# A change to a kernel

A Trainium2 kernel in Tile for eight cores. Each change is traced through the code before it is run; then its result is given, and at the end why.

## The inputs

From the reference program:

~~~python
kernel_name = 'mk_conv_preact_d4_conv_nchw2048_r4_1588b6'
~~~

The reference program's inputs, by name, type and shape, before any split over the cores:

~~~text
x: bfloat16 [4, 512, 16, 32]
L0_conv_gate_w: bfloat16 [8, 512]
L0_conv_w1: bfloat16 [8, 1024, 512]
L0_conv_w2: bfloat16 [8, 512, 1024]
L0_conv_w3: bfloat16 [8, 1024, 512]
L1_conv_w3: bfloat16 [512, 1, 3]
L1_conv_w7: bfloat16 [512, 1, 7]
L1_conv_w15: bfloat16 [512, 1, 15]
L1_conv_w_mix: bfloat16 [32, 96]
L2_conv_w3: bfloat16 [512, 1, 3]
L2_conv_w7: bfloat16 [512, 1, 7]
L2_conv_w15: bfloat16 [512, 1, 15]
L2_conv_w_mix: bfloat16 [32, 96]
L3_conv_w3: bfloat16 [512, 1, 3]
L3_conv_w7: bfloat16 [512, 1, 7]
L3_conv_w15: bfloat16 [512, 1, 15]
L3_conv_w_mix: bfloat16 [32, 96]
~~~

## The kernel

This version passes the check below.

~~~python
import contextlib
import numpy as np
import concourse.bass as bass
from concourse import mybir
from concourse.libnrt import PhysicalAddress, get_dma_mask_from_physical, logical_to_physical_core_id
BF = mybir.dt.bfloat16
F32 = mybir.dt.float32
I32 = mybir.dt.int32
U32 = mybir.dt.uint32
ALU = mybir.AluOpType
ACT = mybir.ActivationFunctionType
AX = mybir.AxisListType
GROUPS = [list(range(8))]
NT = 2048
D = 512
F = 1024
W = 96
TL = 32
HP = TL + 8 * W
TAPS = (3, 7, 15)
JB = (2, 3, 5)
JU = (6, 10, 18)
J4 = (8, 12, 20)
NN = 76
NH = 12
NTOK = 304
def input_shard_spec():
    return {}
def _consts():
    p = np.arange(128)
    cb = np.zeros((128, 512), np.float32)
    cb[:, 0:128] = np.eye(128)
    cb[:, 128:256] = (p[:, None] > p[None, :])
    cb[:, 256:384] = 1.0
    cb[:, 384:512] = p[None, :]
    cf = np.zeros((128, 136), np.float32)
    cf[:, 0:128] = (p[:, None] // 16 == p[None, :] // 16) / 16.0
    cf[:, 128:136] = np.arange(8)[None]
    return cb, cf
def kernel(tc, ins, outs, dbg=None):
    nc = tc.nc
    V, S, PE, GP, SY = nc.vector, nc.scalar, nc.tensor, nc.gpsimd, nc.sync
    xin = ins["x"][:, :, :, :].rearrange("b t h d -> (b t) (h d)")
    cbn, cfn = _consts()
    import ml_dtypes
    btab = nc.inline_tensor(cbn.astype(ml_dtypes.bfloat16), name="btab")
    ftab = nc.inline_tensor(cfn, name="ftab")
    hm = np.ones((8, 128, NN), np.float32)
    hm[0::2, :, 0:NH] = 0.0
    htab = nc.inline_tensor(hm.reshape(8, 128 * NN), name="htab")
    with contextlib.ExitStack() as es:
        cp = es.enter_context(tc.sbuf_pool(name="cp", bufs=1))
        wk = es.enter_context(tc.sbuf_pool(name="wk", bufs=2))
        ps = es.enter_context(tc.psum_pool(name="ps", bufs=2))
        pid_s = SY.partition_id()
        ET = mybir.EngineType
        es.enter_context(tc.manual_schedule(engines={ET.PE, ET.Activation, ET.DVE, ET.Pool, ET.SP}))
        def evac(eng, out, in_):
            (S.copy if eng == "S" else V.tensor_copy)(out=out, in_=in_)
        x_own = cp.tile([128, 3, D], BF, name="x_own")
        SY.dma_start(x_own[:, 1:3, :], xin[bass.ds(pid_s * 256, 256), :].rearrange("(b p) d -> p b d", p=128))
        perm = cp.tile([128, 128], BF, name="perm")
        cb = cp.tile([128, 512], BF, name="cb")
        S.dma_start(cb[:], btab[:, :])
        cf = cp.tile([128, 136], F32, name="cf")
        S.dma_start(cf[:], ftab[:, :])
        gate = cp.tile([8, D], BF, name="gate")
        SY.dma_start(gate[:], ins["L0_conv_gate_w"][:, :])
        ident, tri, ones, iot = (cb[:, 128 * i:128 * i + 128] for i in range(4))
        gsum = cf[:, 0:128]
        iota8 = cf[:, 128:136]
        junk = cp.tile([128, 512], BF, name="junk", tag="Sel")
        V.memset(junk[:], 0.0)
        mhalf = cp.tile([128, 4], F32, name="mhalf")
        V.memset(mhalf[:], -0.5)
        onesn = cp.tile([128, 128], BF, name="onesn")
        GP.memset(onesn[:], 1.0 / 8192.0)
        epst = cp.tile([128, 1], F32, name="epst")
        GP.memset(epst[:], 1e-5)
        actw = wk.tile([128, 1], F32, name="actw")
        S.activation(out=actw[:], in_=mhalf[:, 0:1], func=ACT.Silu)
        w1r = cp.tile([128, 8, D], BF, name="w1r", tag="rawA")
        w32r = cp.tile([128, 2, 4096], BF, name="w32r", tag="rawBC")
        w3r = w32r[:, 0].rearrange("p (b d) -> p b d", b=8)
        w2r = w32r[:, 1].rearrange("p (b f) -> p b f", b=4)
        SY.dma_start(w1r[:], ins["L0_conv_w1"][bass.ds(pid_s, 1), :, :].rearrange("o (b p) d -> p (o b) d", p=128))
        SY.dma_start(w3r, ins["L0_conv_w3"][bass.ds(pid_s, 1), :, :].rearrange("o (b p) d -> p (o b) d", p=128))
        SY.dma_start(x_own[:, 0, :], xin[bass.ds((pid_s * 256 + (NT - 128)) % NT, 128), :])
        wmix = cp.tile([32, 3, 96], BF, name="wmix")
        traw = cp.tile([128, 3, 100], BF, name="traw")
        ROFF = (0, 12, 40)
        SOFF = (0, 24, 64)
        for l in range(3):
            SY.dma_start(wmix[:, l, :], ins[f"L{l+1}_conv_w_mix"][:, :])
            for s, k in enumerate(TAPS):
                SY.dma_start(traw[:, l, ROFF[s]:ROFF[s] + 4 * k].rearrange("p (h k) -> p h k", k=k), ins[f"L{l+1}_conv_w{k}"][:, :, :].rearrange("(h p) o k -> p h (o k)", p=128))
        SY.dma_start(w2r, ins["L0_conv_w2"][bass.ds(pid_s, 1), :, :].rearrange("o (b p) f -> p (o b) f", p=128))
        hmask = cp.tile([128, NN], F32, name="hmask")
        SY.dma_start(hmask[:], htab[bass.ds(pid_s, 1), :].rearrange("o (p f) -> (o p) f", p=128))
        RP = cp.tile([128, 4, 3, 136], BF, name="RP")
        GP.memset(RP[:], 0.0)
        Ts = {}
        TAGS = {(1, 0): "w3T", (1, 1): "w2T", (2, 0): "xs0", (2, 1): "w1T", (2, 2): "rawBC"}
        def t_alloc(l, s):
            T = Ts[l, s] = cp.tile([128, 16, J4[s], 32], BF, name=f"T{l}{s}", tag=TAGS.get((l, s), f"T{l}{s}"))
            GP.memset(T[:, :, 0:2, :], 0.0)
        wup = ps.tile([128, 512], F32, name="wup", tag="Y")
        def warm(n, w=512):
            for _ in range(n):
                PE.matmul(wup[:, 0:w], lhsT=junk[:, 0:128], rhs=junk[:, 0:w], start=True, stop=True)
        for a in range(4):
            V.tensor_copy(out=perm[:, 32 * a:32 * a + 32], in_=cb[:, 32 * (3 - a):32 * (3 - a) + 32])
        warm(8)
        t_alloc(0, 2)
        t_alloc(0, 1)
        gT = cp.tile([128, 4, 8], BF, name="gT")
        sg = cp.tile([128, 8], F32, name="sg")
        mrn = cp.tile([128, 3, 3], F32, name="mrn")
        Mk = cp.tile([128, 3, 8], BF, name="Mk")
        Wg = cp.tile([128, 3, 8], F32, name="Wg")
        def gating(bs, first):
            n = len(bs)
            sl_ = slice(bs[0], bs[0] + n)
            def t(name, shape, dt=F32):
                return wk.tile([128, n] + shape, dt, name=f"{name}{n}", bufs=1)
            if first:
                gtp = ps.tile([128, 4, 8], BF, name="gtp", tag="sm")
                for c in range(4):
                    PE.transpose(gtp[:, c, :], gate[:, 128 * c:128 * c + 128], ident[0:8, 0:8])
            xtp = ps.tile([128, 8, 128], BF, name="xtp", tag="Y")
            for i, b in enumerate(bs):
                for c in range(4):
                    PE.transpose(xtp[:, i * 4 + c, :], x_own[:, b, 128 * c:128 * c + 128], ident)
            if first:
                S.copy(out=gT[:], in_=gtp[:])
                warm(3)
            xT = wk.tile([128, 8, 128], BF, name="xT", bufs=1)
            S.copy(out=xT[:, 0:4 * n, :], in_=xtp[:, 0:4 * n, :])
            st6 = t("st6", [6])
            mv = t("mv", [2])
            for i, b in enumerate(bs):
                V.bn_stats(out=st6[:, i, :], in_=x_own[:, b, :])
                V.bn_aggr(out=mv[:, i, :], in_=st6[:, i, :])
            me = t("me", [2])
            V.tensor_copy(out=me[:, :, 0], in_=mv[:, :, 0])
            V.tensor_tensor(out=me[:, :, 1], in0=mv[:, :, 0], in1=mv[:, :, 0], op=ALU.mult)
            V.tensor_tensor(out=me[:, :, 1], in0=me[:, :, 1], in1=mv[:, :, 1], op=ALU.add)
            yield
            gps = ps.tile([128, 2 * n], F32, name="gps", tag="sm")
            PE.matmul(gps[:], lhsT=gsum, rhs=me[:].rearrange("p b k -> p (b k)"), start=True, stop=True)
            gm = t("gm", [2])
            V.tensor_copy(out=gm[:].rearrange("p b k -> p (b k)"), in_=gps[:])
            var = t("var", [])
            V.tensor_tensor(out=var[:], in0=gm[:, :, 0], in1=gm[:, :, 0], op=ALU.mult)
            V.tensor_scalar(out=mrn[:, sl_, 0], in0=gm[:, :, 0], scalar1=-1.0, scalar2=None, op0=ALU.mult)
            V.scalar_tensor_tensor(out=var[:], in0=gm[:, :, 1], scalar=1e-5, in1=var[:], op0=ALU.add, op1=ALU.subtract)
            GP.tensor_tensor(out=mrn[:, sl_, 1], in0=var[:], in1=mhalf[:, 0:n], op=ALU.pow)
            lg = ps.tile([128, 3, 8], F32, name="lg", tag="sm")
            if first:
                for c in range(4):
                    PE.matmul(lg[:, 2, :], lhsT=ones, rhs=gT[:, c, :], start=(c == 0), stop=(c == 3))
                V.tensor_copy(out=sg[:], in_=lg[:, 2, :])
            for i in range(n):
                for c in range(4):
                    PE.matmul(lg[:, i, :], lhsT=xT[:, i * 4 + c, :], rhs=gT[:, c, :], start=(c == 0), stop=(c == 3))
            m8 = t("m8", [8])
            ix = t("ix", [8], U32)
            lc = t("lc", [8])
            for i, b in enumerate(bs):
                V.scalar_tensor_tensor(out=lc[:, i, :], in0=sg[:], scalar=mrn[:, b, 0:1], in1=lg[:, i, :], op0=ALU.mult, op1=ALU.add)
            for i, b in enumerate(bs):
                V.max(out=m8[:, i, :], in_=lc[:, i, :])
            for i, b in enumerate(bs):
                V.max_index(out=ix[:, i, :], in_max=m8[:, i, :], in_values=lc[:, i, :])
            yield
            ixf = t("ixf", [2])
            V.tensor_copy(out=ixf[:], in_=ix[:, :, 0:2])
            tk = t("tk", [2, 8])
            V.tensor_tensor(out=tk[:], in0=iota8.unsqueeze(1).unsqueeze(1).broadcast_to([128, n, 2, 8]), in1=ixf[:].unsqueeze(3).broadcast_to([128, n, 2, 8]), op=ALU.is_equal)
            V.tensor_tensor(out=Mk[:, sl_, :], in0=tk[:, :, 0, :], in1=tk[:, :, 1, :], op=ALU.add)
            yield
            V.tensor_tensor(out=mrn[:, sl_, 2], in0=mrn[:, sl_, 0], in1=mrn[:, sl_, 1], op=ALU.mult)
            yield
            dd = t("dd", [])
            V.tensor_tensor(out=dd[:], in0=m8[:, :, 0], in1=m8[:, :, 1], op=ALU.subtract)
            V.tensor_tensor(out=dd[:], in0=dd[:], in1=mrn[:, sl_, 1], op=ALU.mult)
            th = t("th", [])
            S.activation(out=th[:], in_=dd[:], func=ACT.Tanh, scale=0.5)
            yield
            gw = t("gw", [2])
            for k in range(2):
                V.tensor_scalar(out=gw[:, :, k], in0=th[:], scalar1=0.5 - k, scalar2=0.5, op0=ALU.mult, op1=ALU.add)
            V.tensor_tensor(out=tk[:], in0=tk[:], in1=gw[:].unsqueeze(3).broadcast_to([128, n, 2, 8]), op=ALU.mult)
            V.tensor_tensor(out=Wg[:, sl_, :], in0=tk[:, :, 0, :], in1=tk[:, :, 1, :], op=ALU.add)
            yield
        w1T = cp.tile([128, 4, F], BF, name="w1T", tag="w1T")
        w3T = cp.tile([128, 4, F], BF, name="w3T", tag="w3T")
        w2T = cp.tile([128, 8, D], BF, name="w2T", tag="w2T")
        def wtile(wr, c2):
            tp = ps.tile([128, 2, 1024], BF, name="tpw", tag="A")
            for c in range(2):
                for fb in range(8):
                    PE.transpose(tp[:, c, 128 * fb:128 * fb + 128], wr[:, fb, 128 * (2 * c2 + c):128 * (2 * c2 + c) + 128], ident)
            return tp
        def wevac(wT, c2, c, tp, eng):
            evac(eng, wT[:, 2 * c2 + c, :], tp[:, c, :])
        def w2piece(i, eng):
            tp = ps.tile([128, 1024], BF, name="tpw2", tag="Y")
            for f in range(2):
                for db in range(4):
                    PE.transpose(tp[:, 512 * f + 128 * db:512 * f + 128 * db + 128], w2r[:, db, 128 * (2 * i + f):128 * (2 * i + f) + 128], ident)
            evac(eng, w2T[:, 2 * i:2 * i + 2, :].rearrange("p f d -> p (f d)"), tp[:])
        G0 = gating([1, 2], True)
        next(G0)
        next(G0)
        tpa = wtile(w1r[:], 0)
        wevac(w1T, 0, 0, tpa, "S")
        wevac(w1T, 0, 1, tpa, "S")
        next(G0)
        SC = ps.tile([128, 3, 8], F32, name="SC", tag="sm")
        PE.matmul(SC[:, 1:3, :], lhsT=tri, rhs=Mk[:, 1:3, :], start=True, stop=False, skip_group_check=True)
        PE.matmul(SC[:, 1, :], lhsT=ones, rhs=Mk[:, 2, :], start=False, stop=True, skip_group_check=True)
        tpb = wtile(w1r[:], 1)
        warm(2)
        sla = wk.tile([128, 2, 8], F32, name="sla", bufs=1)
        V.tensor_scalar(out=sla[:], in0=Mk[:, 1:3, :], scalar1=1000.0, scalar2=float(W - 1 - 1000), op0=ALU.mult, op1=ALU.add)
        next(G0)
        xn0 = cp.tile([128, 2, D], BF, name="xn0")
        def norm0(b):
            V.tensor_scalar(out=xn0[:, b, :], in0=x_own[:, 1 + b, :], scalar1=mrn[:, 1 + b, 1:2], scalar2=mrn[:, 1 + b, 2:3], op0=ALU.mult, op1=ALU.add)
        norm0(0)
        sl2 = wk.tile([128, 16, 2], BF, name="sl2", bufs=1)
        V.tensor_tensor(out=sl2[:], in0=sla[:].rearrange("p b e -> p (b e)").unsqueeze(2).broadcast_to([128, 16, 2]), in1=SC[:, 1:3, :].rearrange("p b e -> p (b e)").unsqueeze(2).broadcast_to([128, 16, 2]), op=ALU.subtract)
        P = cp.tile([128, 2, 8, W], BF, name="P", tag="P")
        for b in range(2):
            V.tensor_tensor(out=P[:, b].rearrange("p e (x y) -> p e x y", y=2),
                            in0=iot[:, 0:W].rearrange("p (x y) -> p x y", y=2).unsqueeze(1).broadcast_to([128, 8, W // 2, 2]),
                            in1=sl2[:, 8 * b:8 * b + 8, :].unsqueeze(2).broadcast_to([128, 8, W // 2, 2]), op=ALU.is_equal)
            if b == 0:
                norm0(1)
        xs = [cp.tile([128, 8, 2, W], BF, name=f"xs{z}", tag=f"xs{z}") for z in range(2)]
        xr = [cp.tile([128, 8, 2, W], BF, name=f"xr{z}", tag=f"xr{z}") for z in range(2)]
        with tc.collective(replica_groups=GROUPS, shared_outs=[xr[0][:], xr[1][:]], sems=2) as cc:
            incs = []
            for z in range(2):
                for ci in range(2):
                    c = 2 * z + ci
                    if ci:
                        dpa = ps.tile([128, 2, 512], F32, name="dpa", tag="A")
                    for eh in range(2):
                        if ci:
                            dpf = dpa[:, eh, 0:4 * W]
                        else:
                            dpf = ps.tile([128, 4 * W], F32, name="dp", tag="Y")[:]
                        for b in range(2):
                            PE.matmul(dpf, lhsT=xn0[:, b, 128 * c:128 * c + 128], rhs=P[:, b, 4 * eh:4 * eh + 4, :].rearrange("p e w -> p (e w)"), start=(b == 0), stop=(b == 1))
                        evac("SV"[eh], xs[z][:, 4 * eh:4 * eh + 4, ci, :], dpf.rearrange("p (e w) -> p e w", w=W))
                incs.append(cc.remote_dma_broadcast_einops(xr[z][:].rearrange("p s c w -> p s (c w)"), xs[z][:].rearrange("p s c w -> p s (c w)"), remote_sem=cc.sems[z], rearrange="R P S F -> S P R F"))
            for z in range(2):
                cc.wait_inc(cc.sems[z], incs[z], acquire=[xr[z][:]])
        for b in range(4):
            for s, K in enumerate(TAPS):
                GP.tensor_copy(out=RP[:, b, :, SOFF[s]:SOFF[s] + 4 * JU[s]].rearrange("p l (h u) -> p l h u", u=JU[s])[:, :, :, b:b + K],
                               in_=traw[:, :, ROFF[s]:ROFF[s] + 4 * K].rearrange("p l (h k) -> p l h k", k=K))
        wevac(w1T, 1, 0, tpb, "S")
        wevac(w1T, 1, 1, tpb, "V")
        for c2 in range(2):
            tpc = wtile(w3r, c2)
            wevac(w3T, c2, 0, tpc, "S")
            wevac(w3T, c2, 1, tpc, "V")
        G1 = gating([0], False)
        next(G1)
        wsel = cp.tile([128, 4, 408, 2], BF, name="wsel")
        def taps(h4):
            tp = ps.tile([128, 512], F32, name="tapp", tag="Y")
            for b in range(4):
                PE.matmul(tp[32 * b:32 * b + 32, 0:408], lhsT=ident[:, 32 * h4:32 * h4 + 32], rhs=RP[:, b].rearrange("p l n -> p (l n)"), start=True, stop=True, skip_group_check=True)
            S.copy(out=wsel[:, h4], in_=tp[:, 0:408].unsqueeze(2).broadcast_to([128, 408, 2]))
        wmT = cp.tile([128, 3, 3, 32], BF, name="wmT")
        mp = ps.tile([128, 9, 32], F32, name="mp", tag="sm")
        for i in range(9):
            for b in range(4):
                PE.matmul(mp[32 * b:32 * b + 32, i, :], lhsT=wmix[:, i // 3, 32 * (i % 3):32 * (i % 3) + 32], rhs=ident[0:32, 0:32], start=(i == 0), stop=(i == 8), skip_group_check=True)
        S.copy(out=wmT[:].rearrange("p l i c -> p (l i) c"), in_=mp[:])
        rel = cp.tile([128, 3, 8], F32, name="rel")
        yr2 = cp.tile([128, 2, 8, 256], BF, name="yr2", tag="rawA")
        yr = [yr2[:, z] for z in range(2)]
        ys = cp.tile([128, 2, 8, 256], BF, name="ys", tag="w1T")
        Sel = cp.tile([128, 8, 4, NN], BF, name="Sel", tag="Sel")
        sTb = {1: cp.tile([128, 8, 128], BF, name="sT1", tag="P"), 2: cp.tile([128, 8, 128], BF, name="sT2", tag="xs1"), 0: cp.tile([128, 8, 128], BF, name="sT0")}
        def sel_build(b, e4):
            for e in range(e4 * 4, e4 * 4 + 4):
                V.tensor_scalar(out=sTb[b][:, e, :], in0=iot, scalar1=rel[:, b, e:e + 1], scalar2=Wg[:, b, e:e + 1], op0=ALU.is_equal, op1=ALU.mult)
        def sel_piece(b, e4, eng):
            tp = ps.tile([128, 4, 128], BF, name="tp", tag="Y")
            for k in range(4):
                PE.transpose(tp[:, k, :], sTb[b][:, e4 * 4 + k, :], ident)
            n0, n1, t0 = (0, NH, 80) if b == 0 else (NH + 32 * (b - 1), NH + 32 * b, 0)
            evac(eng, Sel[:, e4 * 4:e4 * 4 + 4, :, n0:n1], tp[:, :, t0:].rearrange("p e (n a) -> p e a n", a=4))
        t_alloc(0, 0)
        t_alloc(1, 2)
        cch = tc.collective(replica_groups=GROUPS, shared_outs=[yr2[:]], sems=2)
        ccy = cch.__enter__()
        def t_chunks(l, eng, s):
            if (l, s) not in Ts:
                t_alloc(l, s)
            T = Ts[l, s]
            for h in range(16):
                r = (16 * s + h) % 3
                o0 = l * 136 + SOFF[s] + (h // 4) * JU[s]
                eng.tensor_tensor(out=T[:, h, 2:, :].rearrange("p u (x y) -> p u x y", y=2),
                                  in0=wsel[:, h % 4, o0:o0 + JU[s], :].unsqueeze(2).broadcast_to([128, JU[s], 16, 2]),
                                  in1=wmT[:, l, r, :].rearrange("p (x y) -> p x y", y=2).unsqueeze(1).broadcast_to([128, JU[s], 16, 2]), op=ALU.mult)
                yield 0.05 + 0.0176 * JU[s]
        def all_chunks(lst):
            for l, s in lst:
                yield from t_chunks(l, V, s)
        chunks = all_chunks([(0, 2), (0, 1), (0, 0), (1, 2)])
        def fill(us):
            while us > 0:
                c = next(chunks, None)
                if c is None:
                    return
                us -= c
        hT = cp.tile([128, 8, HP], BF, name="hT", tag="hT")
        GP.memset(hT[:, :, 0:TL], 0.0)
        HC = 4 * W
        SB = [(1, 0), (1, 1), (2, 0), (2, 1), (0, 0), (0, 1)]
        def extra(i):
            if i == 0:
                next(G1)
            if i == 1:
                next(G1)
            if i == 2:
                next(G1)
                PE.matmul(SC[:, 0, :], lhsT=tri, rhs=Mk[:, 0, :], start=True, stop=True, skip_group_check=True)
                next(G0)
                next(G1)
            if i == 3:
                for b0, b1, k in ((0, 1, TL - 1), (1, 3, TL + W - 1)):
                    V.tensor_scalar(out=rel[:, b0:b1, :], in0=SC[:, b0:b1, :], scalar1=-1.0, scalar2=float(k), op0=ALU.mult, op1=ALU.add)
                next(G0)
            if i == 4:
                next(G1)
            if i < 4:
                taps(i)
            if 4 <= i < 8:
                w2piece(i - 4, "SV"[i % 2])
            if 7 <= i < 13:
                sel_build(*SB[i - 7])
            if i == 4:
                list(t_chunks(2, GP, 0))
            if i == 8:
                list(t_chunks(2, GP, 2))
            if i in (5, 6, 7):
                fill(0.3)
            if i >= 13:
                fill(0.7)
        for f in range(8):
            for hh in range(2):
                pp = ps.tile([128, 2, 512], F32, name="pp", tag="A")
                for i, wT in enumerate((w1T, w3T)):
                    for c in range(4):
                        PE.matmul(pp[:, i, 0:HC].rearrange("p (s w) -> p s w", w=W), lhsT=wT[:, c, 128 * f:128 * f + 128], rhs=xr[c // 2][:, 4 * hh:4 * hh + 4, c % 2, :], start=(c == 0), stop=(c == 3))
                sl = wk.tile([128, HC], BF, name="sl", bufs=3)
                S.activation(out=sl[:], in_=pp[:, 0, 0:HC], func=ACT.Silu)
                V.tensor_tensor(out=hT[:, f, TL + hh * HC:TL + hh * HC + HC], in0=sl[:], in1=pp[:, 1, 0:HC], op=ALU.mult)
                extra(2 * f + hh)
        if True:
            cc = ccy
            incs = []
            for z in range(2):
                for d2 in range(4):
                    yp = ps.tile([128, 2, 256], F32, name="yp", tag="Y")
                    for k in range(2):
                        d = 2 * d2 + k
                        for f in range(8):
                            PE.matmul(yp[:, k, :], lhsT=hT[:, f, W * d:W * d + 128], rhs=w2T[:, f, 256 * z:256 * z + 256], start=(f == 0), stop=(f == 7))
                    evac("S", ys[:, z, 2 * d2:2 * d2 + 2, :], yp[:])
                    fill(1.6)
                incs.append(cc.remote_dma_broadcast_einops(yr[z], ys[:, z], remote_sem=cc.sems[z], rearrange="R P S F -> S P R F"))
            for z in range(2):
                cc.wait_inc(cc.sems[z], incs[z], acquire=[yr[z]])
        cch.__exit__(None, None, None)
        for i in range(6):
            sel_piece(*SB[i], "SV"[i % 2])
        fill(99)
        list(t_chunks(1, GP, 1))
        list(t_chunks(1, GP, 0))
        list(t_chunks(2, GP, 1))
        S.activation(out=actw[:], in_=hT[:, 7, 0:1], func=ACT.Sqrt, scale=0.0)
        cv5 = cp.tile([128, 5, 16, NN], BF, name="cv5", tag="hT")
        xb = cp.tile([128, 16, NN], BF, name="xb0", tag="P")
        sq = cv5[:, 4]
        stp = ps.tile([128, 2, NN], F32, name="stp", tag="sm")
        def square(xb, h0, h1, n0):
            S.activation(out=sq[:, h0:h1, n0:], in_=xb[:, h0:h1, n0:], func=ACT.Square)
        def stats(stp, xb, h0, h1, n0, first, last):
            for h in range(h0, h1):
                PE.matmul(stp[:, 0, n0:], lhsT=onesn[:], rhs=xb[:, h, n0:], start=(first and h == h0), stop=False, skip_group_check=True)
            for h in range(h0, h1):
                PE.matmul(stp[:, 1, n0:], lhsT=onesn[:], rhs=sq[:, h, n0:], start=False, stop=(last and h == h1 - 1), skip_group_check=True)
        identp = ident.rearrange("p (n a) -> p a n", a=4)
        cpts = []
        for z in range(2):
            cpt = ps.tile([128, 2, 512], F32, name="cpt", tag="A")
            cpts.append(cpt[:, :, 0:NTOK].rearrange("p c (a n) -> p c a n", a=4))
            for ci in range(2):
                cc_ = slice(128 * (2 * z + ci), 128 * (2 * z + ci) + 128)
                PE.matmul(cpts[z][:, ci, :, 0:NH], lhsT=x_own[:, 0, cc_], rhs=identp[:, :, 20:32], start=True, stop=False, skip_group_check=True)
                for b in range(2):
                    PE.matmul(cpts[z][:, ci, :, NH + 32 * b:NH + 32 * b + 32], lhsT=x_own[:, 1 + b, cc_], rhs=identp, start=False, stop=False, skip_group_check=True)
        xnat = cp.tile([128, 4, 4, NN], BF, name="xnat", tag="xr1")
        sqn = sq.rearrange("p (c a) n -> p c a n", a=4)
        for z in range(2):
            for ci in range(2):
                for e in range(8):
                    PE.matmul(cpts[z][:, ci].rearrange("p a n -> p (a n)"), lhsT=yr[z][:, e, 128 * ci:128 * ci + 128], rhs=Sel[:, e].rearrange("p a n -> p (a n)"), start=False, stop=(e == 7), skip_group_check=True)
                evac("SV"[ci], xnat[:, 2 * z + ci], cpts[z][:, ci])
            S.activation(out=sqn[:, 2 * z:2 * z + 2], in_=xnat[:, 2 * z:2 * z + 2], func=ACT.Square)
            for a in range(4):
                for hh in range(4):
                    q = 3 - a
                    evac("V", xb[32 * q:32 * q + 32, 8 * z + hh:8 * z + 8:4, :], xnat[32 * hh:32 * hh + 32, 2 * z:2 * z + 2, a, :])
        for z in range(2):
            for k, src in ((0, xnat), (1, sqn)):
                for ci in range(2):
                    for a in range(4):
                        PE.matmul(stp[:, k, :], lhsT=onesn[:], rhs=src[:, 2 * z + ci, a, :], start=(z + k + ci + a == 0), stop=(z + k + ci + a == 6), skip_group_check=True)
        if dbg is not None:
            SY.dma_start(dbg["x1"][:, :], xb[:].rearrange("p h n -> p (h n)"))
        for l in range(3):
            n0 = 4 * l
            nw = NN - n0
            ng = 19 - l
            red = wk.tile([128, 2, 19], F32, name="red")
            V.tensor_reduce(out=red[:, :, l:], in_=stp[:, :, n0:].rearrange("p k (g f) -> p k g f", f=4), axis=AX.X, op=ALU.add)
            m2 = wk.tile([128, 19], F32, name="m2")
            V.tensor_tensor(out=m2[:, l:], in0=red[:, 0, l:], in1=red[:, 0, l:], op=ALU.mult)
            vv = wk.tile([128, 19], F32, name="vv")
            V.tensor_tensor(out=vv[:, l:], in0=red[:, 1, l:], in1=m2[:, l:], op=ALU.subtract)
            rn = wk.tile([128, 19], F32, name="rn")
            S.activation(out=vv[:, l:], in_=vv[:, l:], func=ACT.Sqrt, bias=epst[:])
            V.reciprocal(out=rn[:, l:], in_=vv[:, l:])
            re = wk.tile([128, 2, 19, 4], BF, name="re")
            V.tensor_tensor(out=re[:, 0, l:, :], in0=hmask[:].rearrange("p (g f) -> p g f", f=4)[:, l:, :], in1=rn[:, l:].unsqueeze(2).broadcast_to([128, ng, 4]), op=ALU.mult)
            V.scalar_tensor_tensor(out=re[:, 1, l:, :], in0=red[:, 0, l:].unsqueeze(2).broadcast_to([128, ng, 4]), scalar=-1.0, in1=re[:, 0, l:, :], op0=ALU.mult, op1=ALU.mult)
            ref = re[:].rearrange("p k g f -> p k (g f)")
            xn = cv5[:, 2 + l % 2]
            for g2 in range(2):
                for k, op in ((0, ALU.mult), (1, ALU.add)):
                    for g in (2 * g2, 2 * g2 + 1):
                        hs = slice(4 * g, 4 * g + 4)
                        V.tensor_tensor(out=xn[:, hs, n0:], in0=(xn if k else xb)[:, hs, n0:], in1=ref[:, k, n0:].unsqueeze(1).broadcast_to([128, 4, nw]), op=op)
            n1 = n0 + 4
            if l < 2:
                xb2 = cv5[:, l]
                stp = ps.tile([128, 2, NN], F32, name="stp", tag="sm")
            else:
                xb2 = cp.tile([128, 16, NN], BF, name="xb3", tag="xr0")[:]
                of = outs[0][:, :, :, :].rearrange("b t h d -> (b t) (h d)").rearrange("(s n a) c -> n s a c", s=8, a=4)
                fo2 = cp.tile([64, 2, 4, 8, 32], BF, name="fo2", tag="Sel")
                fin0 = cp.tile([64, 8, 1024], BF, name="fin0", tag="T01")
                fin1 = cp.tile([64, 8, 1024], BF, name="fin1", tag="w3T")
                fin = [fin0, fin1]
                cco = es.enter_context(tc.collective(replica_groups=GROUPS, shared_outs=[fin0[:], fin1[:]], sems=2))
                def to_tokens(h0, nh, eng):
                    tp = ps.tile([64, 4, 128], F32, name="tpo", tag="Y")
                    for k in range(nh):
                        PE.matmul(tp[:, k, :], lhsT=xb2[:, h0 + k, NH:], rhs=perm[:], start=(k == 0), stop=(k == nh - 1), skip_group_check=True)
                    evac(eng, fo2[:, h0 // 8, :, h0 % 8:h0 % 8 + nh, :], tp[:, 0:nh].rearrange("p h (a d) -> p a h d", a=4))
                def send(z):
                    for arm in tc.SwitchCoreId([ET.Pool], n=256):
                        me = arm.logical % 8
                        phys = [logical_to_physical_core_id(arm.logical - me + r, arm.node_id_4) for r in range(8)]
                        masks = [get_dma_mask_from_physical(p, phys[0]) for p in phys]
                        to = PhysicalAddress.from_phys(phys[0], node_id=arm.node_id_4)
                        if me:
                            cco.remote_dma(fin[z][:, me, :], fo2[:, z].rearrange("p a h d -> p (a h d)"), remote_sem=cco.sems[z], pid=to.pnc, routing_id=to.rid, dma_engine_mask=masks[me])
                        else:
                            cco.wait_entry_barrier(synchronizes=[fin[z][:, 1:, :]])
                            cco.wait_inc(cco.sems[z], sum(bin(m).count("1") for m in masks[1:]), acquire=[fin[z][:, 1:, :]])
            for g in range(4):
                if g % 2 == 0:
                    cv = ps.tile([128, 2, 512], F32, name="cv", tag="A")
                cvg = cv[:, g % 2, 0:4 * NN].rearrange("p (h n) -> p h n", n=NN)
                first = True
                for hh in range(4):
                    if l == 2 and g >= 2 and hh == 1:
                        for h0 in ((0, 4), (8,))[g - 2]:
                            to_tokens(h0, 4, "S")
                        if g == 2:
                            send(0)
                    h = 4 * g + hh
                    o = cvg[:, hh, n1:]
                    for i3 in range(3):
                        i_ = 3 * h + i3
                        s, hs = i_ // 16, i_ % 16
                        J = JB[s]
                        Th = Ts[l, s][:, hs, :, :].rearrange("p u d -> p (u d)")
                        for j in range(J):
                            jj = J - 1 - j
                            rhs = xn[:, hs, n1 - j:NN - j]
                            PE.matmul(o, lhsT=Th[:, 128 * jj:128 * jj + 128], rhs=rhs, start=first, stop=(hh == 3 and i3 == 2 and jj == 0), skip_group_check=True)
                            first = False
                V.tensor_tensor(out=xb2[:, 4 * g:4 * g + 4, n1:], in0=cvg[:, :, n1:], in1=xb[:, 4 * g:4 * g + 4, n1:], op=ALU.add)
                if l == 2 and g == 3:
                    to_tokens(12, 2, "S")
                    to_tokens(14, 2, "V")
                    send(1)
                if l < 2:
                    square(xb2, 4 * g, 4 * g + 4, n1)
                    if g:
                        stats(stp, xb2, 4 * g - 4, 4 * g, n1, g == 1, False)
                    if g == 3:
                        stats(stp, xb2, 12, 16, n1, False, True)
            xb = xb2
            if dbg is not None:
                GP.memset(xb2[:, :, 0:n1], 0.0)
                SY.dma_start(dbg[f"x{l+2}"][:, :], xb2.rearrange("p h n -> p (h n)"))
        for z in range(2):
            with tc.If(pid_s == 0):
                SY.dma_start(of[:, 0, :, 256 * z:256 * z + 256], fo2[:, z].rearrange("p a h d -> p a (h d)"))
                for a in range(4):
                    SY.dma_start(of[:, 1:, a, 256 * z:256 * z + 256], fin[z][:, 1:, 256 * a:256 * a + 256])
~~~

## The check

Each version is built for the chip and then run in the instruction-level simulator with its race detector on. The run must end, and the outputs must be finite and agree with the reference within bounds. A version can fail by a data race, a semaphore race, a deadlock, NaN or inf, wrong values, a read of memory that it has not written, or a refusal by the build. The simulator fills memory that was never written with NaN and refuses most reads of bytes that still belong to an earlier tile. Tile gives a tile its slot at its first write; tiles of one tag take their slots in the order in which the code first writes them, while other ready work may be reordered; a deadlock over slots is found when the kernel is built.

## Change 1, to the kernel above

~~~diff
--- before.py
+++ after.py
@@ -33,7 +33,8 @@
     cb[:, 128:256] = (p[:, None] > p[None, :])
     cb[:, 256:384] = 1.0
     cb[:, 384:512] = p[None, :]
-    cf = np.zeros((128, 136), np.float32)
+    cf = np.zeros((128, 137), np.float32)
+    cf[80:, 136] = 1.0
     cf[:, 0:128] = (p[:, None] // 16 == p[None, :] // 16) / 16.0
     cf[:, 128:136] = np.arange(8)[None]
     return cb, cf
@@ -62,7 +63,7 @@
         perm = cp.tile([128, 128], BF, name="perm")
         cb = cp.tile([128, 512], BF, name="cb")
         S.dma_start(cb[:], btab[:, :])
-        cf = cp.tile([128, 136], F32, name="cf")
+        cf = cp.tile([128, 137], F32, name="cf")
         S.dma_start(cf[:], ftab[:, :])
         gate = cp.tile([8, D], BF, name="gate")
         SY.dma_start(gate[:], ins["L0_conv_gate_w"][:, :])
@@ -283,6 +284,8 @@
                 PE.matmul(mp[32 * b:32 * b + 32, i, :], lhsT=wmix[:, i // 3, 32 * (i % 3):32 * (i % 3) + 32], rhs=ident[0:32, 0:32], start=(i == 0), stop=(i == 8), skip_group_check=True)
         S.copy(out=wmT[:].rearrange("p l i c -> p (l i) c"), in_=mp[:])
         rel = cp.tile([128, 3, 8], F32, name="rel")
+        lred = cp.tile([128, 1], F32, name="lred")
+        full = cp.tile([128, 1], I32, name="full")
         yr2 = cp.tile([128, 2, 8, 256], BF, name="yr2", tag="rawA")
         yr = [yr2[:, z] for z in range(2)]
         ys = cp.tile([128, 2, 8, 256], BF, name="ys", tag="w1T")
@@ -333,6 +336,7 @@
                 next(G1)
             if i == 2:
                 next(G1)
+                V.tensor_scalar(out=Mk[:, 0, :], in0=Mk[:, 0, :], scalar1=cf[:, 136:137], scalar2=None, op0=ALU.mult)
                 PE.matmul(SC[:, 0, :], lhsT=tri, rhs=Mk[:, 0, :], start=True, stop=True, skip_group_check=True)
                 next(G0)
                 next(G1)
@@ -342,6 +346,14 @@
                 next(G0)
             if i == 4:
                 next(G1)
+                late = wk.tile([128, 3, 8], BF, name="late", bufs=1)
+                V.tensor_scalar(out=late[:, 0, :], in0=rel[:, 0, :], scalar1=0.0, scalar2=None, op0=ALU.is_lt)
+                V.tensor_scalar(out=late[:, 1:3, :], in0=rel[:, 1:3, :], scalar1=float(TL), scalar2=None, op0=ALU.is_lt)
+                V.tensor_tensor(out=late[:], in0=late[:], in1=Mk[:], op=ALU.mult)
+                lsum = ps.tile([128, 24], F32, name="lsum", tag="sm")
+                PE.matmul(lsum[:], lhsT=ones, rhs=late[:].rearrange("p b e -> p (b e)"), start=True, stop=True)
+                V.tensor_reduce(out=lred[:], in_=lsum[:], axis=AX.X, op=ALU.add)
+                V.tensor_copy(out=full[:], in_=lred[:])
             if i < 4:
                 taps(i)
             if 4 <= i < 8:
@@ -384,11 +396,51 @@
         cch.__exit__(None, None, None)
         for i in range(6):
             sel_piece(*SB[i], "SV"[i % 2])
+        over = nc.values_load(full[0:1, 0:1], engines=(ET.PE, ET.Activation, ET.DVE, ET.SP), min_val=0, max_val=1 << 20)
+        xd = cp.tile([128, 4, 384], BF, name="xd", tag="w3T")
+        acc = cp.tile([128, 3, D], F32, name="acc", tag="w2T")
+        fb = cp.tile([128, 12, 512], BF, name="fb", tag="hT")
+        with tc.If(over != 0):
+            for b in range(3):
+                V.tensor_scalar(out=fb[:, 0, :], in0=x_own[:, b, :], scalar1=mrn[:, b, 1:2], scalar2=mrn[:, b, 2:3], op0=ALU.mult, op1=ALU.add)
+                tp = ps.tile([128, 4, 128], BF, name="tpd", tag="Y")
+                for c in range(4):
+                    PE.transpose(tp[:, c, :], fb[:, 0, 128 * c:128 * c + 128], ident)
+                S.copy(out=xd[:, :, 128 * b:128 * b + 128], in_=tp[:])
+                V.tensor_copy(out=acc[:, b, :], in_=x_own[:, b, :])
+            for e in range(8):
+                ya = ps.tile([128, 2, 512], F32, name="ya", tag="A")
+                yb = ps.tile([128, 512], F32, name="yb", tag="sm")
+                pp = ps.tile([128, 2, 512], F32, name="ppd", tag="A")
+                for f in range(8):
+                    raw = fb[:, 3 * (f % 2):3 * (f % 2) + 3, :]
+                    wt = fb[:, 6:9, :]
+                    fs = slice(128 * f, 128 * f + 128)
+                    SY.dma_start(raw[:, 0, :], ins["L0_conv_w1"][e, fs, :])
+                    SY.dma_start(raw[:, 1, :], ins["L0_conv_w3"][e, fs, :])
+                    SY.dma_start(raw[:, 2, :].rearrange("p (b f) -> p b f", b=4), ins["L0_conv_w2"][e, :, fs].rearrange("(b p) f -> p b f", p=128))
+                    for k in range(3):
+                        tp = ps.tile([128, 4, 128], BF, name="tpd", tag="Y")
+                        for c in range(4):
+                            PE.transpose(tp[:, c, :], raw[:, k, 128 * c:128 * c + 128], ident)
+                        evac("SVS"[k], wt[:, k, :], tp[:].rearrange("p c f -> p (c f)"))
+                    for k in range(2):
+                        for c in range(4):
+                            PE.matmul(pp[:, k, 0:384], lhsT=wt[:, k, 128 * c:128 * c + 128], rhs=xd[:, c, :], start=(c == 0), stop=(c == 3))
+                    S.activation(out=fb[:, 9, 0:384], in_=pp[:, 0, 0:384], func=ACT.Silu)
+                    V.tensor_tensor(out=fb[:, 10, 0:384], in0=fb[:, 9, 0:384], in1=pp[:, 1, 0:384], op=ALU.mult)
+                    for b in range(3):
+                        PE.matmul(yb[:] if b == 2 else ya[:, b, :], lhsT=fb[:, 10, 128 * b:128 * b + 128], rhs=wt[:, 2, :], start=(f == 0), stop=(f == 7), skip_group_check=True)
+                for b in range(3):
+                    V.scalar_tensor_tensor(out=acc[:, b, :], in0=yb[:] if b == 2 else ya[:, b, :], scalar=Wg[:, b, e:e + 1], in1=acc[:, b, :], op0=ALU.mult, op1=ALU.add)
+            for b in range(3):
+                V.tensor_copy(out=x_own[:, b, :], in_=acc[:, b, :])
+            V.memset(Sel[:], 0.0)
         fill(99)
         list(t_chunks(1, GP, 1))
         list(t_chunks(1, GP, 0))
         list(t_chunks(2, GP, 1))
-        S.activation(out=actw[:], in_=hT[:, 7, 0:1], func=ACT.Sqrt, scale=0.0)
+        S.activation(out=actw[:], in_=epst[:], func=ACT.Sqrt)
         cv5 = cp.tile([128, 5, 16, NN], BF, name="cv5", tag="hT")
         xb = cp.tile([128, 16, NN], BF, name="xb0", tag="P")
         sq = cv5[:, 4]
~~~

### Trace

1. Hunks in order.
- `_consts`: cf grows to 137 columns, and column 136 is 1.0 on rows 80..127.
- The cf tile grows to [128,137] F32.
- New cp tiles `lred` (F32) and `full` (I32), one column each.
- `extra(2)`: Mk[:,0,:] is scaled by the mask.
- `extra(4)`: `late` (wk, bufs=1), `lsum` (PSUM tag "sm"), a reduce into `lred`, a copy into `full`.
- After the collective: `values_load`, tiles `xd` (tag w3T), `acc` (w2T), `fb` (hT), and a `tc.If` holding a dense recompute in PSUM tags Y, A and sm.
- The Sqrt warm-up reads epst instead of hT.

2. Constants. ftab takes its shape from cfn, so both sides of `S.dma_start(cf[:], ftab[:, :])` are [128,137]. `gsum` (0:128) and `iota8` (128:136) do not move. The assignment of column 136 is not overwritten, because the later assignments stop at 136. This closes.

3. Does masking Mk[:,0,:] change a selected halo row? `tri` is p > m, so SC[m] counts later rows only. For m >= 80 every row p > m has mask 1.0, so SC is unchanged. Rows below 80 get different rel values, but `sel_piece` takes t0 = 80 when b == 0. Mk[:,0] is written in G1's third segment, reached in `extra(1)`, before the mask in `extra(2)`. `tk`, which builds Wg, is a separate tile, so Wg is not masked. The scalar is an F32 [128,1] operand at the data's start partition. This closes.

4. Overflow flag. rel is written at i == 3 for b = 0 (TL-1 = 31 minus SC) and b = 1, 2 (127 minus SC). `late` uses rel < 0 for the halo, meaning SC > 31, and rel < 32 for own blocks, meaning SC > 95. These are the first unrepresented slots of TL = 32 and W = 96. Multiplying by Mk keeps only chosen rows. All three blocks of `late` are written before the in-place multiply, and every Mk block was written earlier. `ones` is cb columns 256:384, so lsum holds the sum over partitions in every row. The reduce gives an F32 [128,1], and the copy converts it to I32. The count is at most 3*128*8 = 3072, below 1<<20. This closes.

5. PSUM tag sm with two slots. First writes run gtp, gps, lg, SC, mp, gps, lg, lsum, then yb, then stp. SC is last read at i == 3 when rel is formed; the second lg is last read at i == 0. At i == 4 both slots can be released, so does lsum wait on anything later? No: its predecessors have finished their code uses. lsum occupies 96 bytes and yb 2 KiB, exactly one bank. The totals stay A 2x2, Y 2x1, sm 2x1 = 8 banks.

6. A slots inside the branch. For e = 0, pp is written first (f = 0), then ya, one slot each. At e = 1 a fresh pp needs a slot: pp(0) ended with its last Silu and multiply at f = 7, so one frees. ya(1) needs the slot of ya(0), read by the accumulate on DVE in e = 0. At e = 7 the pattern is the same. The earlier FFN pp tiles have no later reader. `cpt` takes A after the branch. There is no cycle.

7. Could accumulation groups clear one another? ya[:,0] and ya[:,1] are separate banks, and yb is a third. The Trainium skill's PSUM page says a starting matmul clears its own 2 KiB bank in the written quadrants; each of these banks has one group, started at f = 0 and finished at f = 7. pp[:,0] and pp[:,1] use separate banks too, 384 columns each. No group is cleared.

8. SBUF tags. hT: 8*800*2 = 12800 bytes, against fb 12*512*2 = 12288 and cv5 12160. The old warm-up read hT[:,7,0:1] after this point, which would keep hT alive behind fb's first write; the last hunk replaces it with epst, written by Pool at the top. hT then ends with the yp matmuls. w3T: xd is 3072 bytes, placed between w3T and T10, whose first write is the memset in `t_chunks(1, GP, 0)` after the branch. w2T: acc is 6144 bytes, before T11 (12288). `fill(99)` can allocate only T02, T01, T00 and T12, none of these tags. Code order matches slot order. Growth outside the tags is about a hundred bytes, so no space sum is needed.

9. Branch data, first trip e = 0, f = 0. fb[:,0] is written with the normalised block, transposed, and evacuated to xd; b = 0, 1, 2 fill columns 0:384. raw is fb 0:3 on even f and 3:6 on odd f, wt is 6:9, and 9 and 10 hold Silu and product. w1[e, fs, :] is [128,512]; w2[e, :, fs] becomes [128,4,128], matching the destination. Transposed w1 gives [d, f], so pp is [f, token]; transposed w2 gives [f, d], so ya is [token, d]. fb[:,9,0:384] and fb[:,10,0:384] are written before their reads. At f = 7, raw is 3:6. acc starts as x_own and adds Wg times y. All three Wg blocks were formed by i = 4.

10. Does the branch leave the later path consistent? x_own takes the full result, and Sel is zeroed after all six `sel_piece` calls wrote it. The cpt accumulation then adds yr times 0, with yr finite. Not taken, x_own and Sel stay as before. Either arm gives the right sum.

11. Engines. The value is loaded on PE, Activation, DVE and SP. The body uses exactly PE, S, V and SY; `evac` with "SVS" adds only S and V. No GP instruction appears, so Pool needs no register. Pool's later memsets of T10 and T11 depend on xd and acc, accessed only in the branch. Could Pool wait for an increment from a skipped body? Tile generates the semaphores and treats the block as one unit; the kernel's closing `tc.If(pid_s == 0)` likewise skips DMA instructions on most cores. Nothing printed shows a hand-counted wait crossing the branch.

12. Collectives. cch has exited before the branch, and cco opens at l == 2. fin1 shares tag w3T but follows T10, as before. No remote write targets xd, acc or fb. Silu inside the block needs a table set that holds it; the skill's ScalarE page says a load is put before every activation that needs one.

13. Weighing. No operand, slot or value fault was found. The riskiest new access is the conditional first write of fb, xd and acc in reused slots, closed by the removal of the hT read and by T10, T11 and cv5 being written only after the block. What remains is how the builder treats a four-engine branch under the manual schedule. The forecast is a pass.

Verdict before the run: it passes the check (chance of passing: 77 in 100).

### Result

The version passed the check.

## Why change 1 passed

A near version deadlocked:

~~~text
concourse.bass_interp.DeadlockException: Deadlock detected!
Tile fb_1095 (needed by I-1096, BassTileConditionalBlock from kernel.py::403) is waiting for a slot of tag 'hT' of pool 'cp' (bufs=1); all of that tag's slots are held by hT_457.
If the tiles on a line above must be live at the same time, raise bufs= for their tag or give some of them another tag.
Core 0, ins I-3349, InstTensorTensor from kernel.py::314 deadlocked waiting for instruction I-1096, BassTileConditionalBlock from kernel.py::403 to start in instruction I-3349
Core 0, ins I-3351, InstMemset from kernel.py::107 deadlocked waiting for instruction I-1104, InstTensorCopy from kernel.py::410 to start in instruction I-3351
[cut]
~~~

From that version to this one:

~~~diff
--- before.py
+++ after.py
@@ -441,5 +441,5 @@
         list(t_chunks(1, GP, 0))
         list(t_chunks(2, GP, 1))
-        S.activation(out=actw[:], in_=hT[:, 7, 0:1], func=ACT.Sqrt, scale=0.0)
+        S.activation(out=actw[:], in_=epst[:], func=ACT.Sqrt)
         cv5 = cp.tile([128, 5, 16, NN], BF, name="cv5", tag="hT")
         xb = cp.tile([128, 16, NN], BF, name="xb0", tag="P")
~~~

The tightest place is tag hT in pool cp, which has one slot. hT must be finished before `fb = cp.tile([128, 12, 512], BF, name="fb", tag="hT")` is first written inside `with tc.If(over != 0):`. In the passing version hT's last reader is the `yp` matmul using `lhsT=hT[:, f, W * d:W * d + 128]`, which stands before the branch, so hT can be released. The Sqrt warm-up after the branch reads `epst[:]`, which is filled at the top.

The near version kept `S.activation(out=actw[:], in_=hT[:, 7, 0:1], func=ACT.Sqrt, scale=0.0)` after the branch. hT then still had an accessor that the manual schedule, which lists Activation, keeps behind the conditional block, while the block waited for hT's slot: a cycle. The message says exactly that: fb_1095, needed by the conditional block I-1096, waits for tag 'hT' (bufs=1), all held by hT_457. The stalled tensor_tensor and memset are instructions waiting for that block or for one inside it. `scale=0.0` makes the value read irrelevant but not the access.

The deciding rule comes from the message: when all of a tag's slots are held by earlier tiles, a conditional block that needs a slot of that tag waits. Why the late read holds it follows from the code's order, which `tc.manual_schedule` fixes on Activation.

On a chip. No chip run of this version is shown, and a pass in the simulator leaves that open.

The trace in hindsight. The forecast was right. Step 8 decided it: it named the removed hT read as what would keep hT alive behind fb's first write, and the near version's message confirms it.

The sizes in step 8 recount: hT 8*800*2 = 12800, fb 12288, cv5 12160, T11 16*12*32*2 = 12288. One detail of step 8 is wrong but harmless: `fill(99)` allocates no tile at all, because T02, T01, T00 and T12 were allocated by explicit `t_alloc` calls before `chunks` was first drawn on. Its conclusion, that `fill(99)` touches none of the reused tags, stands.

Step 13 left open how the builder treats a four-engine branch under the manual schedule; the pass shows that the builder accepts it. Whether the taken arm was run is not shown.

To carry over. When a conditional block first writes a tile that reuses a one-slot tag, look for any later access to the tag's previous tile, even one whose value does not matter such as a table warm-up.
